# A change to a kernel

A Trainium2 kernel in raw Bass. Each change is traced through the code before it is run; then its result is given, and at the end why.

## The inputs

From the reference program:

~~~python
kernel_name = 'mk_adaln_d2_jaxref_r8_91f52a'
~~~

The reference program's inputs, by name, type and shape:

~~~text
L0_attn_hidden_states: float32 [2, 1024, 128]
L0_attn_w_q: float32 [1024, 128]
L0_attn_w_k: float32 [256, 128]
L0_attn_w_v: float32 [256, 128]
L0_attn_w_o: float32 [128, 1024]
L0_attn_w_kgen: float32 [3, 128]
L0_attn_b_kgen: float32 [3]
L0_attn_w_conv: float32 [128, 1, 3]
L0_attn_b_conv: float32 [128]
L0_ffn_norm_g: float32 [128]
L0_ffn_norm_b: float32 [128]
L0_ffn_slot_g: float32 [128]
L0_ffn_slot_b: float32 [128]
L0_ffn_scale: float32 [1]
L0_ffn_slot_embeds: float32 [16, 64, 128]
L0_ffn_Wg: float32 [16, 128, 256]
L0_ffn_bg: float32 [16, 256]
L0_ffn_Wu: float32 [16, 128, 256]
L0_ffn_bu: float32 [16, 256]
L0_ffn_Wd: float32 [16, 256, 128]
L0_ffn_bd: float32 [16, 128]
L0_c: float32 [2, 128]
L0_wmod: float32 [128, 768]
L1_attn_W_key: float32 [16, 128, 64]
L1_attn_W_query: float32 [16, 128, 64]
L1_attn_W_values: float32 [16, 128, 64]
L1_attn_W_output: float32 [16, 64, 128]
L1_attn_Bias_key: float32 [16, 64]
L1_attn_Bias_query: float32 [16, 64]
L1_attn_Bias_values: float32 [16, 64]
L1_attn_Bias_output: float32 [128]
L1_ffn_router_w: float32 [16, 128]
L1_ffn_gate_up_proj: float32 [16, 128, 256]
L1_ffn_down_proj: float32 [16, 128, 128]
L1_ffn_shared_gate_w: float32 [512, 128]
L1_ffn_shared_up_w: float32 [512, 128]
L1_ffn_shared_down_w: float32 [128, 512]
L1_c: float32 [2, 128]
L1_wmod: float32 [128, 768]
~~~

## The kernel

This version passes the check below. Parts that the changes do not touch are left out, as marked.

~~~python
from contextlib import ExitStack
import concourse.bass as bass
from concourse import mybir
from concourse.alu_op_type import AluOpType as ALU
F32 = mybir.dt.float32
FR = mybir.dt.float32r
BF16 = mybir.dt.bfloat16
I32 = mybir.dt.int32
ACT = mybir.ActivationFunctionType
AX = mybir.AxisListType.X
ds = bass.ds
P = 128
NB = 2
T = 1024
NT = T // P
BANK = 512
HALF = T // BANK
HD = 64
HEADS = 16
PAIRS = HEADS // 2
# ... lines 21 to 23 left out
NC = T // CHUNK
E0, F0, SLOTS = 16, 256, 64
E1, F1, SF = 16, 128, 512
QSCALE = HD ** -0.5
EPS_LN = 1e-5
EPS_MASK = 1e-10
# ... lines 30 to 36 stand in the diff
    CONST_AT[_name] = _at
    _at += _cols
CONST_TOTAL = _at
UNITS1 = E1 + SF // F1
LN_STEPS = 4
MOD_STEPS = 9
# ... lines 43 to 45 left out
def layer_program(nc, A, out):
    ctx = ExitStack()
    with ctx:
        def sb(name, shape, dt=F32):
            return ctx.enter_context(nc.sbuf_tensor(name, shape, dt))
        def sem(name):
            return ctx.enter_context(nc.semaphore(name))
        consts = sb("consts", [P, CONST_TOTAL])
        def const(name, lo=0, hi=None):
            at = CONST_AT[name]
            return consts[:, at + lo:at + (CONST_COLS[name] if hi is None else hi)]
        ident = const("ident")
        ident_b = sb("ident_b", [P, P], BF16)
        neg_b = sb("neg_b", [P, P], BF16)
        chunk_sum = const("chunk").rearrange("p (a c) -> p a c", a=4)
# ... lines 61 to 64 left out
        hT = sb("hT", [P, T + 2])
# ... lines 66 to 92 left out
        QA = [sb(f"QA{i}", [P, T], FR) for i in range(2)]
        QB = [sb(f"QB{i}", [P, T], FR) for i in range(2)]
# ... lines 95 to 101 left out
        E = EE[0]
        U = sb("U", [P, PAIRS, T])
# ... lines 104 to 107 left out
        spread = sb("spread", [P, T], FR)
# ... lines 109 to 118 left out
        key_rows = U[:, 6:8, :]
        gsign = U[:, 3, 0:4 * P].rearrange("p (l h d) -> p l h d", l=2, h=2)
        gabs = U[:, 3, 4 * P:8 * P].rearrange("p (l h d) -> p l h d", l=2, h=2)
        seT = sb("seT", [P, T])
        slot_aff = U[:, 2, 0:2 * P].rearrange("p (k d) -> p k d", k=2)
        norm_aff = sb("norm_aff", [P, 2, P])
        scale_b = sb("scale_b", [P, 1])
        xfT = U[:, 0, :]
        slT = U[:, 1, :]
        slot_tok = U[:, 2, :].rearrange("p (t d) -> p t d", t=NT)
        neg_rows = [att_in[0:1, :], Vlater[0:1, :, :, :].rearrange("p t h d -> p (t h d)")[:, 0:T]]
        Uf = U[:, :, :].rearrange("p n t -> p (n t)")
        u_at = [3 * T]
        def in_u(cols, rows=P):
# ... lines 133 to 135 left out
            return Uf[0:rows, at:at + cols]
# ... lines 137 to 145 left out
        gel = [EE[1][:, i, 0:P].rearrange("p (f s) -> p f s", f=2) for i in range(2)]
        act0 = [EE[1][:, i, P:2 * P].rearrange("p (f s) -> p f s", f=2) for i in range(2)]
        router = sb("router", [P, E1])
        lg = U[:, 3, 0 * P:1 * P].rearrange("p (t e) -> p t e", t=NT)
        top = sb("top", [P, NT])
        eq = U[:, 3, 1 * P:2 * P].rearrange("p (t e) -> p t e", t=NT)
# ... lines 152 to 161 stand in the diff
        ac1 = [E[:, 4 + i, :] for i in range(2)]
        wmod = U[:, 4:6, :].rearrange("p a b -> p (a b)")[:, 0:12 * P].rearrange("p (l n) -> p l n", l=2)
        wsh = E[:, 6:8, :].rearrange("p a b -> p (a b)")[:, 0:3 * SF]
        PS = ctx.enter_context(nc.psum_tensor("PS", [P, 8 * BANK], F32))
        def banks(first, cols=T, lo=0, rows=P):
            return PS[0:rows, first * BANK + lo:first * BANK + lo + cols]
# ... lines 168 to 171 left out
        s_out = sem("s_out")
        s_held = sem("s_held")
# ... lines 174 to 191 left out
        S = layer_sems("w_in proj_q q_hi q_lo proj_k k_hi k_lo proj_v v_out p1_full p1_max "
                       "m_both m_top mt_ps m_rows p2_full p2_f p2_exp u_full u_out o_full")
        s_full = sem("s_full")
# ... lines 195 to 201 left out
        p3_mul = sem("p3_mul")
        k_copy = sem("k_copy")
        v_copy = sem("v_copy")
        later = sem("later")
        f_exp = sem("f_exp")
# ... lines 207 to 210 left out
        den_out = sem("den_out")
# ... lines 212 to 224 left out
        xf_act = sem("xf_act")
        xd_full = sem("xd_full")
        xd_out = sem("xd_out")
        cb_full = sem("cb_full")
        xw_ones = sem("xw_ones")
        rt_full = sem("rt_full")
        rt_link = sem("rt_link")
        rt_sig_in = sem("rt_sig_in")
# ... lines 233 to 241 stand in the diff
        y_up = sem("y_up")
# ... lines 243 to 250 stand in the diff
            def __init__(self, eng, semaphore, base):
                self.eng, self.semaphore, self.base, self.n = eng, semaphore, base, 0
            def done(self, ins):
                ins.then_inc(self.semaphore, 1)
                self.n += 1
                self.eng.wait_ge(self.semaphore, self.base + self.n)
        def place(g, u):
            return (g, u) if u < GH else (g + 1, u - GH)
        def has_prev2(i, u):
            return not (isinstance(i, int) and i < 2)
        def run_heads(eng, head):
            head(0, 0, 0, has_prev=False, has_next=True, has_second=True, last=False)
            head(1, 0, 1, has_prev=True, has_next=True, has_second=True, last=False)
            with eng.Fori(0, GROUPS - 1) as g:
                for u in range(2, GH + 2):
                    head(g * GH + u, *place(g, u), has_prev=True, has_next=True, has_second=True, last=False)
            with eng.Fori(GROUPS - 1, GROUPS) as g:
                for u in range(2, GH):
                    head(g * GH + u, g, u, has_prev=True, has_next=u < GH - 1, has_second=u < GH - 2, last=True)
# ... lines 270 to 273 left out
        def _(sp):
            for dst, src in [(consts[:, :], A["consts"]), (conv_w[:, :], A["conv_w"]), (conv_b[:, :], A["conv_b"]),
                             (kgen_w[:, :], A["kgen_w"]), (kgen_b[:, :], A["kgen_b"].partition_broadcast(P)),
                             (bo1[:, :], A["bo1"]),
                             (bq[0:HD, :], A["bq1"]), (bq[HD:P, :], A["bq1"]), (bk[0:HD, :], A["bk1"]), (bk[HD:P, :], A["bk1"]),
                             (slot_aff[:, 0, :], A["slot_g"].partition_broadcast(P)),
                             (slot_aff[:, 1, :], A["slot_b"].partition_broadcast(P)),
                             (scale_b[:, :], A["scale"].partition_broadcast(P)),
                             (norm_aff[:, 0, :], A["norm_g"].partition_broadcast(P)),
                             (norm_aff[:, 1, :], A["norm_b"].partition_broadcast(P)),
                             (router[:, :], A["router"]), (key_rows, A["key_rows"]),
                             (x[:, :, :], A["slots"])]:
                sp.dma_start(dst, src).then_inc(s_const, 16)
            for q in start_at_one:
                sp.sem_inc(q, 1)
            sp.wait_ge(ln_out, 1)
            with sp.Fori(0, NB) as b:
                sp.wait_ge(s_out, 1 + b * 16)
                sp.dma_start(x[:, :, :], A["hidden"][ds(b, 1)].squeeze(0).rearrange("(t p) d -> p t d", p=P)).then_inc(s_x, 16)
                sp.dma_start(ccol[:, :], A["c"][ds(b, 1)].squeeze(0)).then_inc(s_c, 16)
                sp.dma_start(wmod[:, :, :], A["wmod"]).then_inc(s_c, 16)
                for L in range(2):
# ... lines 296 to 300 left out
                    sp.sem_inc(s_held, 1)
                    sp.wait_ge(S[1 - L]["proj_q"], q_used)
                    sp.sem_inc(s_held, 1)
                    sp.wait_ge(S[1 - L]["proj_k"], k_used)
                    sp.sem_inc(s_held, 1)
                    sp.wait_ge(S[1 - L]["o_full"], wo_used)
                    sp.sem_inc(s_held, 1)
                    sp.dma_start(wo[:, :, :], A[f"wo{L}"]).then_inc(S[L]["wo_in"], 16)
                    with sp.Fori(0, GROUPS) as g:
# ... lines 310 to 313 left out
                        sp.sem_inc(s_held, 1)
                        w_in = S[L]["w_in"]
                        for half in range(2):
                            cols = slice(half * HD, half * HD + HD)
                            sp.dma_start(wq_s[:, :, cols], A[f"wq{L}"][:, ds(g * 4, 4), :]).then_inc(w_in, 16)
                            if L == 0:
                                sp.dma_start(wk_s[:, 0, cols], A["wk0"][:, ds(g, 1), :].squeeze(1)).then_inc(w_in, 16)
                            else:
                                sp.dma_start(wk_s[:, :, cols], A["wk1"][:, ds(g * 4, 4), :]).then_inc(w_in, 16)
                        if L == 0:
                            sp.dma_start(wv_s[:, 0:HD], A["wv0"][:, ds(g * HD, HD)]).then_inc(w_in, 16)
                        else:
                            sp.dma_start(wv_s[:, :], A["wv1"][:, ds(g * 256, 256)]).then_inc(w_in, 16)
                            sp.dma_start(bv_s[:, :], A["bv1"][:, ds(g * 256, 256)]).then_inc(w_in, 16)
                    if L == 0:
                        with sp.Fori(0, E0 // 2) as j:
                            for i in range(2):
                                sp.wait_ge(S[0]["o_full"], 1 + b + 1)
                                sp.sem_inc(s_held, 1)
                                sp.wait_ge(xd_full, 1 + b * (E0 // 2) + j)
                                e = j * 2 + i
                                sp.dma_start(wg_s[i], A["Wg"][ds(e, 1)].squeeze(0)).then_inc(xw[i], 16)
                                sp.dma_start(wu_s[i], A["Wu"][ds(e, 1)].squeeze(0)).then_inc(xw[i], 16)
                                sp.dma_start(wd_s[i], A["Wd"][ds(e, 1)].squeeze(0).rearrange("(h p) d -> p h d", p=P)).then_inc(xw[i], 16)
                                sp.dma_start(bgu_s[i][:, :, :], A["bgu"][ds(e, 1)].squeeze(0)).then_inc(xw[i], 16)
                                sp.dma_start(bd_s[i][:, :], A["bd"][ds(e, 1)]).then_inc(xw[i], 16)
# ... lines 340 to 352 stand in the diff
        @block.tensor
        def _(pe):
            def transposed(src, m):
                for t in range(NT):
                    mm = pe.transpose(banks(0, P, t * P), src(t), ident)
                mm.then_inc(tr_ps, 1)
            def attention(L, b):
                s = S[L]
                x_in = att_in if L == 0 else hT[:, 1:T + 1]
# ... lines 362 to 364 left out
                b1_units = 2 * NT if L == 0 else NT + NT // 2
# ... lines 366 to 403 left out
                def maxima(i, g, u, units):
                    n = h0 + i
                    q = QB[u % 2]
                    k = KA[1 if u < 2 else 0] if L == 0 else KA[u % 2]
                    for x in units:
# ... lines 409 to 415 left out
                        if x >= 2:
                            pe.wait_ge(s["p1_max"], 1 + n * b1_units + x - 1)
# ... lines 418 to 424 left out
                def turn_maxima(n):
                    if L == 0:
                        pe.wait_ge(s["p1_max"], 1 + (n + 1) * b1_units)
                    else:
                        pe.wait_ge(s["m_top"], n + 1)
                    for t in range(NT):
                        src = mx[:, t, :] if L == 0 else mx1[:, t:t + 1]
                        mm = pe.transpose(banks(b1[0], P, t * P, rows=m_rows_n), src, ident)
                    mm.then_inc(s["mt_ps"], 1)
                def scores(n, u, t):
# ... lines 435 to 443 left out
                    for lo, hi in spans:
                        pe.matmul(banks(0, hi - lo, lo), KA[kk][:, t * P:(t + 1) * P], QA[par][:, lo:hi],
                                  start=True, stop=False)
                    for lo, hi in spans:
                        mm = pe.matmul(banks(0, hi - lo, lo), KB[kk][0:krows, t * P:(t + 1) * P],
                                       QB[par][0:krows, lo:hi], start=False, stop=True)
# ... lines 450 to 469 left out
                def chunk_weights(n, g, u, t, k_followed):
# ... lines 471 to 475 left out
                    else:
                        pe.wait_ge(p3_mul, 1 + n * NT + t)
# ... lines 478 to 483 left out
                def values0(n, g, u, t, k_followed):
                    if t == 0:
                        pe.wait_ge(s["u_out"], 1 + n)
                        if u == 1:
                            pe.wait_ge(v_copy, 1 + g0 + g + 1)
                        if k_followed:
                            pe.wait_ge(s["v_out"], 1 + g0 + g + 2)
                    pe.wait_ge(p3_mul, 1 + n * NT + t + 1)
# ... lines 492 to 497 left out
                def head0(i, g, u, has_prev, has_next, has_second, last):
# ... lines 499 to 502 left out
                    kf = u == GH - 1 and not last
                    pe.wait_ge(s["m_rows"], n + 1)
                    if has_next:
                        pe.wait_ge(s["q_hi"], 1 + n + 2)
                        pe.wait_ge(s["q_lo"], 1 + n + 2)
                    if u == 1:
                        pe.wait_ge(k_copy, 1 + g0 + g + 1)
                    for t in range(NT):
                        scores(n, u, t)
                        if has_next:
# ... lines 513 to 519 left out
                        if has_next:
# ... lines 521 to 535 left out
                    chunk_sums(n, u, 3).then_inc(s_full, 1)
                    if has_next:
                        turn_maxima(n + 1)
# ... lines 539 to 544 left out
                    if has_second:
                        if u2 == 0:
                            pe.wait_ge(k_copy, 1 + g0 + g2)
                            pe.wait_ge(p3_mul, 1 + n * NT)
                            project_k(u2)
                            pe.wait_ge(v_copy, 1 + g0 + g2)
                            pe.wait_ge(s["u_out"], 1 + n)
                            project_v(u2)
                def values1(n, u, t):
                    if t == 0:
                        pe.wait_ge(diag, n + 1)
                        pe.wait_ge(s["u_out"], 1 + n)
                        pe.wait_ge(den_out, 1 + n)
# ... lines 558 to 562 left out
                def values_masked(n, g, u):
                    pe.wait_ge(later, 1 + pair_of(g, u) + 1)
# ... lines 565 to 569 left out
                def head1(i, g, u, has_prev, has_next, has_second, last):
# ... lines 571 to 573 left out
                    g2, u2 = place(g, u + 2)
                    new_v = u % 2 == 1 and not (last and u == GH - 1)
                    pe.wait_ge(s["m_rows"], n + 1)
                    if has_prev:
                        pe.wait_ge(f_exp, 1 + n)
                    done = 0
# ... lines 580 to 588 stand in the diff
                            project_v(u1 if u1 else 0)
                        if has_prev:
                            values1(n - 1, up, t)
                        if t == NT - 2 and has_second:
                            if u2 == 0:
                                inputs_ready(g2)
                            if new_v:
                                pe.wait_ge(s["v_out"], 1 + pair_of(g, u) + 2)
# ... lines 597 to 609 stand in the diff
                inputs_ready(0)
                project_q(0)
                project_k(0)
                if L == 0:
                    project_v(0)
                parts_ready(h0, g0)
# ... lines 616 to 621 left out
                maxima(0, 0, 0, range(b1_units))
                turn_maxima(h0)
# ... lines 624 to 642 left out
                for t in range(NT):
                    for p in range(PAIRS):
                        mm = pe.matmul(banks(0, P, t * P), U[:, p, t * P:(t + 1) * P], wo[:, p, :],
# ... lines 646 to 649 left out
            def mixture(b):
                pe.wait_ge(tr_out, 1 + b * TR_CALLS + 2)
                for i in range(2 * NT):
                    kind, t = divmod(i, NT)
                    a, c = (xfT, seT) if kind == 0 else (seT, xfT)
                    first = 2 * (i % 2)
                    if i >= 2:
                        pe.wait_ge(lg_max, b * 2 * NT + i - 1)
                    for half in range(2):
                        mm = pe.matmul(banks(first + half, BANK), a[:, t * P:(t + 1) * P],
# ... lines 660 to 662 left out
                for kind in range(2):
                    for t in range(NT):
                        mm = pe.transpose(banks(4 + 2 * kind, P, t * P, rows=1), mxs[:, kind, t:t + 1], ident)
                mm.then_inc(nm_ps, 1)
                pe.wait_ge(nm_out, b + 1)
                def exponents(kind):
                    for t in range(NT):
                        i = kind * NT + t
                        a, c = (xfT, seT) if kind == 0 else (seT, xfT)
                        first = 2 * (i % 2)
                        if i >= 2:
                            pe.wait_ge(ex_out, b * 2 * NT + i - 1)
                        for half in range(2):
                            cols = slice(half * BANK, (half + 1) * BANK)
                            pe.matmul(banks(first + half, BANK), a[:, t * P:(t + 1) * P], c[:, cols],
                                      start=True, stop=False)
                            mm = pe.matmul(banks(first + half, BANK), ones_row[:, 0:P], neg_rows[1 - kind][:, cols],
# ... lines 680 to 692 left out
                with pe.Fori(0, E0 // 2) as j:
                    pe.wait_ge(tr_out, 1 + b * TR_CALLS + 3)
                    for i in range(2):
                        ex = (b * (E0 // 2) + j) * 2 + i
                        pe.wait_ge(xw[i], (b * (E0 // 2) + j + 1) * 80)
                        pe.wait_ge(xf_act, 1 + ex - i)
                        rhs = slT[:, ds((j * 2 + i) * SLOTS, SLOTS)]
# ... lines 700 to 704 left out
                    pe.wait_ge(xd_out, 1 + b * (E0 // 2) + j)
                    for i in range(2):
                        pe.wait_ge(xf_act, 1 + (b * (E0 // 2) + j) * 2 + i + 1)
# ... lines 708 to 711 left out
                    mm.then_inc(xd_full, 1)
                pe.wait_ge(xd_out, 1 + (b + 1) * (E0 // 2))
# ... lines 714 to 717 left out
                mm.then_inc(cb_full, 1)
            def experts(b):
                pe.wait_ge(tr_out, 1 + b * TR_CALLS + 5)
                for t in range(NT):
                    mm = pe.matmul(banks(2, E1, t * E1), hT[:, 1 + t * P:1 + (t + 1) * P], router[:, :],
                                   start=True, stop=True)
# ... lines 724 to 730 stand in the diff
                    pe.matmul(banks(6 + half, BANK), ones_row[:, 0:P], zero_row, start=True, stop=False,
                              skip_group_check=True)
                def gate_up(y, wg, wu, src):
                    pe.wait_ge(y_silu, 1 + y)
                    for half in range(2):
                        mm = pe.matmul(banks(2 + half, BANK), wg, src[:, half * BANK:(half + 1) * BANK],
                                       start=True, stop=True)
                    mm.then_inc(y_gate, 1)
                    pe.wait_ge(y_act, 1 + y)
                    for half in range(2):
                        mm = pe.matmul(banks(4 + half, BANK), wu, src[:, half * BANK:(half + 1) * BANK],
                                       start=True, stop=True)
                    mm.then_inc(y_up, 1)
                def down(y, a, w):
                    pe.wait_ge(y_act, 1 + y + 1)
                    for t in range(NT):
# ... lines 747 to 775 stand in the diff
                k = SF // F1 - 1
                down(y, ac1[k % 2], wsh[:, 2 * SF + k * P:2 * SF + (k + 1) * P])
            pe.wait_ge(s_const, 18 * 16)
            pe.wait_ge(s_prep, 3)
            pe.wait_ge(ln_out, 1)
            transposed(lambda t: xn[:, t, :], 0)
            with pe.Fori(0, NB) as b:
# ... lines 783 to 804 left out
        def _(act):
# ... lines 806 to 808 left out
            def attention(L, b):
# ... lines 810 to 812 left out
                def high_q(i, u):
                    n = h0 + i
                    act.wait_ge(s["proj_q"], 1 + n + 1)
                    if L == 0:
                        act.activation(QA[u % 2][:, :], banks(0), ACT.Copy)
                        act.activation(QB[u % 2][0:HD, :], banks(0, rows=HD), ACT.Copy).then_inc(s["q_hi"], 1)
                    else:
                        act.activation(QA[u % 2][:, :], banks(2), ACT.Identity, bias=bq[:, ds(i, 1)])
                        act.activation(QB[u % 2][0:HD, :], banks(2, rows=HD), ACT.Identity,
                                       bias=bq[0:HD, ds(i, 1)]).then_inc(s["q_hi"], 1)
                def high_k(i, g, u):
# ... lines 824 to 826 left out
                    else:
                        act.wait_ge(s["proj_k"], 1 + h0 + i + 1)
                        act.activation(KA[u % 2][:, :], banks(4), ACT.Identity, bias=bk[:, ds(i, 1)]).then_inc(s["k_hi"], 1)
# ... lines 830 to 838 left out
                def output(n, g, u):
                    act.wait_ge(s["u_full"], 1 + n + 1)
                    rows = slice(HD * (u % 2), HD * (u % 2) + HD)
                    if L == 0:
                        for half in range(2):
                            ins = act.activation(U[rows, ds(g * 2 + u // 2, 1), half * BANK:(half + 1) * BANK].squeeze(1),
                                                 PS[HD * half:HD * half + HD, 7 * BANK:8 * BANK], ACT.Copy)
                        ins.then_inc(s["u_out"], 1)
                    else:
                        act.activation(lnd[rows, :], PS[HD:P, 6 * BANK:8 * BANK], ACT.Copy).then_inc(den_out, 1)
                def inverse(n, u):
                    rows = slice(HD * (u % 2), HD * (u % 2) + HD)
                    act.wait_ge(den_out, 1 + n + 1)
                    act.activation(lnd[rows, :], lnd[rows, :], ACT.Ln).then_inc(u_ln, 1)
                    act.wait_ge(u_ln, n + 1)
                    act.activation(lnd[rows, :], lnd[rows, :], ACT.Exp, scale=-1.0).then_inc(u_inv, 1)
# ... lines 855 to 857 left out
                def head(i, g, u, has_prev, has_next, has_second, last):
# ... lines 859 to 861 left out
                    for t in range(NT):
# ... lines 863 to 870 left out
                        if L == 1 and t == 3 and u % 2 == 1 and not (last and u == GH - 1):
                            values_out(g * 2 + u // 2 + 1, 1 - u // 2)
                    if L == 0:
                        if has_second:
                            high_q(i + 2, u2)
                        act.wait_ge(s_full, 1 + n + 1)
# ... lines 877 to 882 left out
                    else:
                        act.wait_ge(s["p2_f"], n + 1)
                        act.activation(F[:, :], banks(0), ACT.Exp, bias=eps_col[:, 1:2], scale=QSCALE).then_inc(f_exp, 1)
# ... lines 886 to 907 left out
            with act.Fori(0, NB) as b:
# ... lines 909 to 921 left out
                with act.Fori(0, E0 // 2) as j:
# ... lines 923 to 927 left out
                    act.wait_ge(xd_full, 1 + b * (E0 // 2) + j + 1)
                    act.activation(eo[:, ds(j, 1), 0:P].squeeze(1), banks(2, P), ACT.Copy).then_inc(xd_out, 1)
                std_of(m + 3)
                attention(1, b)
                std_of(m + 4)
# ... lines 933 to 939 stand in the diff
                        silu(b * UNITS1 + j * 2 + i, i)
                for k in range(SF // F1):
                    silu(b * UNITS1 + E1 + k, k % 2)
        @block.vector
        def _(dve):
            def layernorm(src, dst, scale, shift, m):
# ... lines 946 to 948 left out
                step.done(ins)
                dve.sem_inc(s_held, 1)
# ... lines 951 to 954 left out
                step.done(dve.reciprocal(rstd[:, :], std[:, :]))
                for t in range(NT):
                    ins = dve.tensor_scalar(xn[:, t, :], src[:, t, :], mv[:, t, 0:1], rstd[:, t:t + 1],
                                            ALU.subtract, ALU.mult)
                step.done(ins)
                step.done(dve.tensor_tensor(xn[:, :, :], xn[:, :, :],
                                            scale.unsqueeze(1).to_broadcast([P, NT, P]), ALU.mult))
                dve.tensor_tensor(dst, xn[:, :, :], shift.unsqueeze(1).to_broadcast([P, NT, P]),
# ... lines 963 to 968 left out
            def residual(b, k, y, g):
                step = Chain(dve, res_link, b * 8 + 2 * k)
                step.done(dve.tensor_tensor(xn[:, :, :], y, g.unsqueeze(1).to_broadcast([P, NT, P]), ALU.mult))
                step.done(dve.tensor_tensor(x[:, :, :], x[:, :, :], xn[:, :, :], ALU.add))
            def tiles(ap):
                return ap.rearrange("p (t d) -> p t d", t=NT)
            def row_under_k(h, lo, hi, value):
                dve.tensor_scalar(KB[h][HD:HD + 1, lo:hi], consts[HD:HD + 1, 0:hi - lo], 0.0, value,
                                  ALU.mult, ALU.add)
            def modulation(b):
                dve.wait_ge(s_silu, b + 1)
                dve.tensor_copy(sc_b[:, :, :], scol[:, :].unsqueeze(2).to_broadcast([P, 2, P])).then_inc(s_scb, 1)
# ... lines 981 to 985 left out
                step.done(ins)
                parts = mod[:, :, :].rearrange("p l (h k d) -> p l h k d", h=2, k=3)
                step.done(dve.tensor_scalar(parts[:, 0, :, 1, :], parts[:, 0, :, 1, :], 1.0, None, ALU.add))
                step.done(dve.tensor_scalar(parts[:, 1, :, 1, :], parts[:, 1, :, 1, :], 1.0, None, ALU.add))
                for L in range(2):
                    dve.tensor_scalar(gsign[:, L, :, :], parts[:, L, :, 2, :], 0.0, 2.0, ALU.is_ge, ALU.mult)
                    step.done(dve.scalar_tensor_tensor(out=gabs[:, L, :, :], in0=parts[:, L, :, 2, :], scalar=-1.0,
                                                       in1=parts[:, L, :, 2, :], op0=ALU.mult, op1=ALU.max))
                step.done(dve.tensor_scalar(gabs, gabs, 0.25, None, ALU.max))
                for L in range(2):
                    ins = dve.scalar_tensor_tensor(out=parts[:, L, :, 2, :], in0=gsign[:, L, :, :], scalar=-1.0,
                                                   in1=gabs[:, L, :, :], op0=ALU.add, op1=ALU.mult)
                step.done(ins)
# ... lines 999 to 1002 left out
                step.done(dve.memset(hT[:, 0:1], 0.0))
                step.done(dve.memset(hT[:, T + 1:T + 2], 0.0))
                assert step.n == MOD_STEPS, step.n
            def convolution(b):
                step = Chain(dve, cv_link, b * CONV_STEPS)
                dve.wait_ge(tr_out, 1 + b * TR_CALLS + 1)
                step.done(dve.tensor_reduce(ctx_sum[:, :], hT[:, 1:T + 1], AX, ALU.add))
                step.done(dve.tensor_scalar(ctx_sum[:, :], ctx_sum[:, :], 1.0 / T, None, ALU.mult))
                dve.tensor_copy(ctx_b[:, :], ctx_sum[:, :].to_broadcast([P, P])).then_inc(cv_ctx, 1)
                step.done(dve.tensor_scalar(att_in[:, :], hT[:, 0:T], conv_w[:, 0:1], None, ALU.mult))
                for k in range(1, 3):
                    step.done(dve.scalar_tensor_tensor(out=att_in[:, :], in0=hT[:, k:k + T], scalar=conv_w[:, k:k + 1],
                                                       in1=att_in[:, :], op0=ALU.mult, op1=ALU.add))
# ... lines 1016 to 1018 left out
                step.done(dve.tensor_reduce(dsum[:, :], dsig[:, :], AX, ALU.add))
                step.done(dve.tensor_scalar(gate[:, :], dsum[:, :], 1.0 / 3.0, None, ALU.mult))
                dve.tensor_scalar(att_in[:, :], att_in[:, :], conv_b[:, 0:1], gate[:, 0:1],
                                  ALU.add, ALU.mult).then_inc(cv_out, 1)
                assert step.n == CONV_STEPS, step.n
            def attention(L, b):
# ... lines 1025 to 1028 left out
                b1_units = 2 * NT if L == 0 else NT + NT // 2
                def low_q(i, u):
                    n = h0 + i
                    dve.wait_ge(s["q_hi"], 1 + n + 1)
                    if L == 0:
                        dve.tensor_tensor(QA[u % 2][HD:P, :], PS[HD:P, 0:T], QA[u % 2][HD:P, :],
                                          ALU.subtract).then_inc(s["q_lo"], 1)
                    else:
                        dve.scalar_tensor_tensor(out=QA[u % 2][HD:P, :], in0=PS[HD:P, 2 * BANK:4 * BANK],
                                                 scalar=bq[HD:P, ds(i, 1)], in1=QA[u % 2][HD:P, :], op0=ALU.add,
                                                 op1=ALU.subtract).then_inc(s["q_lo"], 1)
                def low_k(i, g, u):
                    if L == 0:
                        dve.wait_ge(s["k_hi"], 1 + g0 + g + 1)
                        dve.tensor_tensor(KB[1][0:HD, :], banks(2, rows=HD), KA[1][0:HD, :],
                                          ALU.subtract).then_inc(s["k_lo"], 1)
                    else:
                        dve.wait_ge(s["k_hi"], 1 + h0 + i + 1)
                        dve.scalar_tensor_tensor(out=KB[u % 2][0:HD, :], in0=banks(4, rows=HD), scalar=bk[0:HD, ds(i, 1)],
                                                 in1=KA[u % 2][0:HD, :], op0=ALU.add,
                                                 op1=ALU.subtract).then_inc(s["k_lo"], 1)
                def maxima(n, units):
                    for x in units:
                        dve.wait_ge(s["p1_full"], n * b1_units + x + 1)
# ... lines 1053 to 1062 left out
                def maxima_rows(n, u):
                    if L == 1:
                        dve.wait_ge(s["p1_max"], 1 + (n + 1) * b1_units)
                        dve.tensor_reduce(mtop1[:, :], mrow1[:, :, :], AX, ALU.max).then_inc(s["m_both"], 1)
                        dve.wait_ge(s["m_both"], n + 1)
                        dve.tensor_tensor(mx1[:, :], mtop1[:, :], const("eps_row"), ALU.max).then_inc(s["m_top"], 1)
                    rows = NC if L == 0 else 1
                    dve.wait_ge(s["mt_ps"], n + 1)
                    dve.tensor_scalar(QB[u % 2][HD:HD + rows, :], banks(b1[0], rows=rows), -1.0, None,
                                      ALU.mult).then_inc(s["m_rows"], 1)
                def normaliser(n):
# ... lines 1074 to 1087 left out
                    dve.tensor_tensor(rp[:, :, :, CQ:2 * CQ], r1[:, :, :, :], rhi[:, :, :, :],
                                      ALU.subtract).then_inc(rp_out, 1)
                    assert step.n == NORM_STEPS, step.n
                def weigh(n, u, t):
                    dve.wait_ge(p3_full, n * NT + t + 1)
                    dve.tensor_tensor(EE[u % 2][:, t, :], EE[u % 2][:, t, :], banks(2), ALU.mult).then_inc(p3_mul, 1)
# ... lines 1094 to 1113 left out
                def output(n, g, u):
                    dve.wait_ge(s["u_full"], 1 + n + 1)
                    rows = slice(HD * (u % 2), HD * (u % 2) + HD)
                    dve.tensor_copy(U[rows, ds(g * 2 + u // 2, 1), :].squeeze(1), PS[0:HD, 6 * BANK:8 * BANK]
                                    ).then_inc(s["u_out"], 1)
                def normalise(n, g, u):
                    dve.wait_ge(s["u_out"], 1 + n + 1)
                    dve.sem_inc(s_held, 1)
                    dve.wait_ge(u_inv, n + 1)
                    rows = slice(HD * (u % 2), HD * (u % 2) + HD)
                    place_u = U[rows, ds(g * 2 + u // 2, 1), :].squeeze(1)
                    dve.tensor_tensor(place_u, place_u, lnd[rows, :], ALU.mult).then_inc(u_norm, 1)
                def head1(i, g, u, has_prev, has_next, has_second, last):
# ... lines 1127 to 1129 left out
                    if has_next:
# ... lines 1131 to 1133 left out
                    if has_next:
                        maxima(n + 1, range(4, b1_units))
                        maxima_rows(n + 1, u + 1)
                    dve.wait_ge(f_exp, 1 + n + 1)
                    dve.sem_inc(s_held, 1)
                    flat = EE[u % 2][:, :, :].rearrange("p t q -> p (t q)")
                    for t in range(NT):
                        at = t * (T + P)
                        ins = dve.copy_predicated(flat[:, at:at + P], const("mask").bitcast(I32),
# ... lines 1143 to 1152 left out
                maxima(h0, range(b1_units))
# ... lines 1154 to 1167 left out
            def mixture(b):
# ... lines 1169 to 1173 left out
                dve.tensor_scalar(neg_rows[0], banks(4, rows=1), -1.0, None, ALU.mult)
                dve.tensor_scalar(neg_rows[1], banks(6, rows=1), -1.0, None, ALU.mult).then_inc(nm_out, 1)
# ... lines 1176 to 1179 left out
                dve.tensor_tensor(slot_tok[:, :, :], wide[:, :, 0:P], rsl[:, :].unsqueeze(2).to_broadcast([P, NT, P]),
                                  ALU.mult).then_inc(sl_out, 1)
                evacuate(slT, 1 + b * TR_CALLS + 2)
                with dve.Fori(0, E0 // 2) as j:
                    for i in range(2):
                        dve.wait_ge(xf_gel, (b * (E0 // 2) + j) * 2 + i + 1)
                        for f in range(2):
                            ins = dve.scalar_tensor_tensor(out=act0[i][:, f, :], in0=banks(i, SLOTS, (2 + f) * SLOTS),
                                                           scalar=bgu_s[i][:, 1, f:f + 1], in1=gel[i][:, f, :],
                                                           op0=ALU.add, op1=ALU.mult)
                        ins.then_inc(xf_act, 1)
# ... lines 1191 to 1193 left out
                dve.tensor_tensor(xn[:, :, :], wide[:, :, 0:P], rsl[:, :].unsqueeze(2).to_broadcast([P, NT, P]),
                                  ALU.mult).then_inc(sl_link, 1)
                dve.wait_ge(sl_link, b * 3 + 3)
                residual(b, 1, xn[:, :, :], mod[:, 0, 5 * P:6 * P])
            def experts(b):
                step = Chain(dve, rt_link, b * ROUTE_STEPS)
                wide = [P, NT, E1]
                dve.wait_ge(rt_full, b + 1)
                step.done(dve.tensor_copy(lg[:, :, :], banks(2, NT * E1).rearrange("p (t e) -> p t e", t=NT)))
                dve.tensor_reduce(top[:, :], lg[:, :, :], AX, ALU.max).then_inc(rt_sig_in, 1)
                dve.wait_ge(rt_sig_in, b + 1)
                step.done(dve.tensor_tensor(eq[:, :, :], lg[:, :, :], top[:, :].unsqueeze(2).to_broadcast(wide),
                                            ALU.is_equal))
                step.done(dve.tensor_tensor(eq[:, :, :], eq[:, :, :],
                                            const("first").unsqueeze(1).to_broadcast(wide), ALU.mult))
                step.done(dve.tensor_reduce(best[:, :], eq[:, :, :], AX, ALU.max))
                step.done(dve.tensor_tensor(eq[:, :, :], eq[:, :, :], best[:, :].unsqueeze(2).to_broadcast(wide),
                                            ALU.is_equal))
# ... lines 1212 to 1230 stand in the diff
                residual(b, 3, tiles(banks(6)), mod[:, 1, 5 * P:6 * P])
            dve.memset(ones_row[:, :], 1.0)
            dve.memset(eps_col[:, 0:1], EPS_LN)
            dve.memset(eps_col[:, 1:2], EPS_MASK)
            dve.memset(V1[0][:, :, :, HD:P], 1.0)
            dve.memset(V1[1][:, :, :, HD:P], 1.0)
# ... lines 1237 to 1239 left out
            dve.tensor_copy(ident_b[:, :], ident)
            dve.tensor_copy(spread[:, :], key_rows[:, 0, :])
            for h in range(2):
                dve.tensor_copy(KB[h][HD:HD + NC, :], key_rows[HD:HD + NC, 1, :])
            dve.tensor_copy(neg_b[:, :], const("neg")).then_inc(s_prep, 1)
            dve.tensor_scalar(slot_aff[:, 0:2, :], slot_aff[:, 0:2, :], scale_b[:, 0:1], None,
                              ALU.mult).then_inc(s_prep, 1)
# ... lines 1247 to 1249 left out
            with dve.Fori(0, NB) as b:
# ... lines 1251 to 1255 left out
                evacuate(hT[:, 1:T + 1], r)
# ... lines 1257 to 1268 left out
                evacuate(hT[:, 1:T + 1], r + 3)
                attention(1, b)
                layernorm(x, xn[:, :, :], mod[:, 1, 4 * P:5 * P], mod[:, 1, 3 * P:4 * P], m + 4)
                evacuate(hT[:, 1:T + 1], r + 4)
                experts(b)
        @block.gpsimd
        def _(pool):
            with pool.Fori(0, NB) as b:
                with pool.Fori(0, GROUPS) as g:
# ... lines 1278 to 1281 left out
                    pool.wait_ge(s_full, 1 + n * GH)
                    pool.sem_inc(s_held, 1)
                    pool.tensor_copy(KA[0][:, :], KA[1][:, :])
                    pool.tensor_copy(KB[0][0:HD, :], KB[1][0:HD, :]).then_inc(k_copy, 1)
                    pool.wait_ge(s["v_out"], 1 + n + 1)
                    pool.wait_ge(s["u_full"], 1 + n * GH)
                    pool.sem_inc(s_held, 1)
                    pool.tensor_copy(V0[0][:, :, :], V0[1][:, :, :]).then_inc(v_copy, 1)
                with pool.Fori(0, PAIRS // 2) as g:
                    for i in range(2):
# ... lines 1292 to 1294 left out
                        for t in reversed(range(NT - 2)):
                            after = V1[i][:, t + 2, :, :] if t == NT - 3 else Vlater[:, t + 1, :, :]
                            ins = pool.tensor_tensor(Vlater[:, t, :, :], after, V1[i][:, t + 1, :, :], ALU.add)
# ... lines 1298 to 1300 left out
                        ins.then_inc(later, 1)
def const_array():
    import numpy as np
    c = np.zeros((P, CONST_TOTAL), np.float32)
    def put(name, a):
        c[:, CONST_AT[name]:CONST_AT[name] + CONST_COLS[name]] = a
    p = np.arange(P)[:, None]
    q = np.arange(P)[None, :]
# ... lines 1309 to 1314 stand in the diff
    put("eps_row", rows)
    a = np.arange(4)[None, :, None]
    col = np.arange(32)[None, None, :]
    put("chunk", (col == 2 * a + (np.arange(P) // CHUNK)[:, None, None]).reshape(P, 4 * 32))
    k = np.arange(T)[None, :]
# ... lines 1320 to 1334 stand in the diff
    a["wk0"] = g("L0_attn_w_k").T.reshape(P, GROUPS, HD)
    a["wv0"] = g("L0_attn_w_v").T
    a["wo0"] = g("L0_attn_w_o").T.reshape(PAIRS, P, P).transpose(1, 0, 2)
    a["kgen_w"] = g("L0_attn_w_kgen").T
    a["kgen_b"] = g("L0_attn_b_kgen")
# ... lines 1340 to 1346 left out
    a["bgu"] = np.stack([g("L0_ffn_bg").reshape(E0, 2, P), g("L0_ffn_bu").reshape(E0, 2, P)], 1).transpose(0, 3, 1, 2)
# ... lines 1348 to 1356 left out
    a["gate_up"] = g("L1_ffn_gate_up_proj")
    a["down"] = g("L1_ffn_down_proj")
    a["wsh"] = np.concatenate([g("L1_ffn_shared_gate_w").T, g("L1_ffn_shared_up_w").T,
                               g("L1_ffn_shared_down_w").T.reshape(SF // P, P, P).transpose(1, 0, 2).reshape(P, SF)], 1)
    return {n: np.ascontiguousarray(v) for n, v in a.items()}
def kernel(**inputs):
# ... lines 1363 to 1366 left out
    A = {n[3:]: nc.dram_tensor(n, a.shape, mybir.dt.from_np(a.dtype), kind="ExternalInput").ap()
         for n, a in arrays.items()}
    out = nc.dram_tensor("out_0", (NB, T, P), F32, kind="ExternalOutput").ap()
    layer_program(nc, A, out)
    r = _run(nc, [arrays], core_ids=[0])
    return r.results[0]["out_0"]
~~~

## The check

Each version is built for the chip and then run in the instruction-level simulator with its race detector on. The run must end, and the outputs must be finite and agree with the reference within bounds. A version can fail by a data race, a semaphore race, a deadlock, NaN or inf, wrong values, a read of memory that it has not written, or a refusal by the build. The simulator fills memory that was never written with NaN and refuses most reads of bytes that still belong to an earlier tile. The race detector takes semaphore waits and drains, with what follows from them, as order. Queue order serves between TensorE's matmuls and transposes, except in the row-tile case below; on another engine it does not order a compute instruction's write after an earlier compute instruction's read, whatever the distance. It also counts as data races, when nothing orders them, two engines on one PSUM bank and 32-partition quadrant, reads included; two matmuls from different row tiles of one tiling mode into one bank and quadrant; and two Pool instructions in which different Q7 cores both read or both write the same 16 partitions, the cores being counted from each operand's start partition. A wait on an engine's compute instruction covers its earlier compute instructions. Most reads of SBUF or PSUM bytes last written under another tensor's name are refused, padding included.

## Change 1, to the kernel above

~~~diff
--- before.py
+++ after.py
@@ -30,7 +30,7 @@
 EPS_TOTAL = 1e-9
 CQ = NC // 2
 CONST_COLS = {"ident": 128, "neg": 128, "mask": 128, "first": 16,
-              "eps_row": NT, "chunk": 4 * 32}
+              "expert": E1, "eps_row": NT, "chunk": 4 * 32}
 CONST_AT = {}
 _at = 0
 for _name, _cols in CONST_COLS.items():
@@ -152,10 +152,12 @@
         best = sb("best", [P, NT])
         sig = sb("sig", [P, NT])
         sc_tok = U[:, 3, 2 * P:3 * P].rearrange("p (t e) -> p t e", t=NT)
-        scT = U[0:E1, 0, :]
+        scT = QA[1][0:2 * E1, :]
+        sel1 = [QA[0][0:2 * E1, i * P:(i + 1) * P] for i in range(2)]
+        sc_hi = QB[0][:, 0:NT * E1].rearrange("p (t e) -> p t e", t=NT)
+        sc_parts = U[:, 3, 4 * P:6 * P].rearrange("p (t e) -> p t e", t=NT)
         wgu1 = [U[:, 1, i * 4 * P:i * 4 * P + 2 * P] for i in range(2)]
         wd1 = [U[:, 1, i * 4 * P + 2 * P:i * 4 * P + 3 * P] for i in range(2)]
-        sel1 = [U[0:E1, 1, i * 4 * P + 3 * P:(i + 1) * 4 * P] for i in range(2)]
         zero_row = U[0:1, 2, 0:BANK]
         xs1 = [E[:, i, :] for i in range(2)]
         sg1 = [E[:, 2 + i, :] for i in range(2)]
@@ -233,9 +235,12 @@
         rt_sig = sem("rt_sig")
         rt_out = sem("rt_out")
         rt_ps = sem("rt_ps")
+        sc_link = sem("sc_link")
         rt_T = sem("rt_T")
         yw = [sem(f"yw{i}") for i in range(2)]
         shw = sem("shw")
+        yd = [sem(f"yd{i}") for i in range(2)]
+        y_sel = sem("y_sel")
         y_sc = sem("y_sc")
         y_xs = sem("y_xs")
         y_gate = sem("y_gate")
@@ -243,8 +248,8 @@
         y_silu = sem("y_silu")
         y_act = sem("y_act")
         y_dn = sem("y_dn")
-        start_at_one = [s_out, s_full, xd_full, y_dn, p3_mul, f_exp, den_out, k_copy, v_copy, xf_act, xd_out, y_gate,
-                        y_silu, y_act, y_xs, later]
+        start_at_one = [s_out, s_full, xd_full, y_dn, p3_mul, f_exp, den_out, k_copy, v_copy, xf_act, xd_out, y_up,
+                        y_silu, y_act, later]
         start_at_one += [S[L][name] for L in range(2) for name in ("proj_v", "proj_q", "proj_k", "q_hi", "q_lo", "k_hi", "k_lo", "v_out", "p1_max",
                                                                "p2_exp", "o_full", "u_out", "u_full")]
         class Chain:
@@ -340,13 +345,20 @@
                     else:
                         sp.wait_ge(S[1]["o_full"], 1 + b + 1)
                         sp.dma_start(wsh, A["wsh"]).then_inc(shw, 16)
-                        with sp.Fori(0, E1 // 2) as j:
+                        def expert_weights(j, first):
                             for i in range(2):
-                                sp.wait_ge(y_gate, 1 + b * UNITS1 + j * 2 + i)
                                 e = j * 2 + i
+                                if not first:
+                                    sp.wait_ge(y_up, b * UNITS1 + e)
+                                    sp.sem_inc(s_held, 1)
                                 sp.dma_start(wgu1[i], A["gate_up"][ds(e, 1)].squeeze(0)).then_inc(yw[i], 16)
-                                sp.dma_start(wd1[i], A["down"][ds(e, 1)].squeeze(0)).then_inc(yw[i], 16)
-                                sp.dma_start(sel1[i], A["sel"][ds(e, 1)].squeeze(0)).then_inc(yw[i], 16)
+                                if not first:
+                                    sp.wait_ge(y_dn, b * UNITS1 + e)
+                                    sp.sem_inc(s_held, 1)
+                                sp.dma_start(wd1[i], A["down"][ds(e, 1)].squeeze(0)).then_inc(yd[i], 16)
+                        expert_weights(0, True)
+                        with sp.Fori(1, E1 // 2) as j:
+                            expert_weights(j, False)
                 sp.wait_ge(res_link, (b + 1) * 8)
                 sp.dma_start(out[ds(b, 1)].squeeze(0).rearrange("(t p) d -> p t d", p=P), x[:, :, :]).then_inc(s_out, 16)
             sp.wait_ge(s_out, 1 + NB * 16)
@@ -580,9 +592,9 @@
                     for t in range(NT):
                         scores(n, u, t)
                         if has_next:
-                            if t == 0:
+                            if t == 1:
                                 parts_ready(n + 1, None)
-                            todo = range(done, min(b1_units, done + 2))
+                            todo = range(done, min(b1_units, done + 2 * (t > 0)))
                             maxima(i + 1, g1, u1, todo)
                             done += len(todo)
                         if t == 3 and new_v:
@@ -597,13 +609,13 @@
                             project_q(u2)
                     if has_prev:
                         values_masked(n - 1, gp, up)
+                    if has_next:
+                        turn_maxima(n + 1)
                     pe.wait_ge(s["p2_exp"], 1 + (n + 1) * NT)
                     for half in range(2):
                         mm = pe.matmul(banks(half, BANK), KB[u % 2][HD:HD + 1, 0:P],
                                        QB[u % 2][HD:HD + 1, half * BANK:(half + 1) * BANK], start=True, stop=True)
                     mm.then_inc(s["p2_f"], 1)
-                    if has_next:
-                        turn_maxima(n + 1)
                     if has_second:
                         pe.wait_ge(s["m_rows"], n + 2)
                         project_k(u2)
@@ -724,7 +736,7 @@
                 mm.then_inc(rt_full, 1)
                 pe.wait_ge(rt_out, b + 1)
                 for t in range(NT):
-                    mm = pe.transpose(banks(4, P, t * P, rows=E1), sc_tok[:, t, :], ident)
+                    mm = pe.transpose(banks(4, P, t * P, rows=2 * E1), sc_parts[:, t, :], ident)
                 mm.then_inc(rt_ps, 1)
                 pe.wait_ge(rt_T, b + 1)
                 for half in range(2):
@@ -747,29 +759,35 @@
                         mm = pe.matmul(banks(6, P, t * P), a[:, t * P:(t + 1) * P], w, start=False, stop=False,
                                        skip_group_check=True)
                     mm.then_inc(y_dn, 1)
-                def routed(j, i):
-                    e = b * E1 + j * 2 + i
-                    y = b * UNITS1 + j * 2 + i
-                    pe.wait_ge(yw[i], (b * (E1 // 2) + j + 1) * 48)
-                    pe.wait_ge(y_xs, 1 + e)
+                def spread_score(e, i):
+                    pe.wait_ge(y_sel, b * E1 + e + 1)
                     for half in range(2):
                         mm = pe.matmul(banks(half, BANK), sel1[i], scT[:, half * BANK:(half + 1) * BANK],
                                        start=True, stop=True)
                     mm.then_inc(y_sc, 1)
-                    if i == 1 or not isinstance(j, int):
-                        down(y - 1, ac1[1 - i], wd1[1 - i])
-                    pe.wait_ge(y_xs, 1 + e + 1)
-                    gate_up(y, wgu1[i][:, 0:F1], wgu1[i][:, F1:2 * F1], xs1[i])
-                for i in range(2):
-                    routed(0, i)
-                with pe.Fori(1, E1 // 2) as j:
+                def routed(j, first=False, last=False):
                     for i in range(2):
-                        routed(j, i)
+                        e = j * 2 + i
+                        y = b * UNITS1 + e
+                        pe.wait_ge(y_xs, b * E1 + e + 1)
+                        if not (last and i == 1):
+                            spread_score(e + 1, 1 - i)
+                        pe.wait_ge(yw[i], (b * (E1 // 2) + j + 1) * 16)
+                        gate_up(y, wgu1[i][:, 0:F1], wgu1[i][:, F1:2 * F1], xs1[i])
+                        if not (first and i == 0):
+                            pe.wait_ge(yd[1 - i], (b * (E1 // 2) + j + i) * 16)
+                            down(y - 1, ac1[1 - i], wd1[1 - i])
+                spread_score(0, 0)
+                routed(0, first=True)
+                with pe.Fori(1, E1 // 2 - 1) as j:
+                    routed(j)
+                routed(E1 // 2 - 1, last=True)
                 pe.wait_ge(shw, (b + 1) * 16)
                 for k in range(SF // F1):
                     y = b * UNITS1 + E1 + k
                     gate_up(y, wsh[:, k * P:(k + 1) * P], wsh[:, SF + k * P:SF + (k + 1) * P], hT[:, 1:T + 1])
                     if k == 0:
+                        pe.wait_ge(yd[1], (b + 1) * (E1 // 2) * 16)
                         down(y - 1, ac1[1], wd1[1])
                     else:
                         down(y - 1, ac1[(k - 1) % 2], wsh[:, 2 * SF + (k - 1) * P:2 * SF + k * P])
@@ -933,7 +951,7 @@
                 act.wait_ge(rt_sig_in, b + 1)
                 act.activation(sig[:, :], top[:, :], ACT.Sigmoid).then_inc(rt_sig, 1)
                 def silu(y, i):
-                    act.wait_ge(y_gate, 1 + y + 1)
+                    act.wait_ge(y_gate, y + 1)
                     act.activation(sg1[i], banks(2), ACT.Silu).then_inc(y_silu, 1)
                 with act.Fori(0, E1 // 2) as j:
                     for i in range(2):
@@ -1212,19 +1230,39 @@
                 assert step.n == ROUTE_STEPS
                 dve.wait_ge(rt_sig, b + 1)
                 dve.tensor_tensor(sc_tok[:, :, :], eq[:, :, :], sig[:, :].unsqueeze(2).to_broadcast(wide),
-                                  ALU.mult).then_inc(rt_out, 1)
+                                  ALU.mult).then_inc(sc_link, 1)
+                dve.wait_ge(sc_link, b * 2 + 1)
+                dve.tensor_copy(sc_hi, sc_tok[:, :, :]).then_inc(sc_link, 1)
+                dve.wait_ge(sc_link, b * 2 + 2)
+                dve.tensor_copy(sc_parts[:, :, 0:E1], sc_hi)
+                dve.tensor_tensor(sc_parts[:, :, E1:2 * E1], sc_tok[:, :, :], sc_hi, ALU.subtract).then_inc(rt_out, 1)
+                def selector(e, i):
+                    dve.tensor_copy(sel1[i], const("expert")[0:2 * E1, ds(e, 1)].to_broadcast([2 * E1, P])
+                                    ).then_inc(y_sel, 1)
+                selector(0, 0)
+                selector(1, 1)
                 dve.wait_ge(rt_ps, b + 1)
                 dve.memset(zero_row, 0.0)
-                dve.tensor_copy(scT[:, :], banks(4, rows=E1)).then_inc(rt_T, 1)
+                dve.tensor_copy(scT[:, :], banks(4, rows=2 * E1)).then_inc(rt_T, 1)
                 def product(y, i):
-                    dve.wait_ge(y_up, y + 1)
+                    dve.wait_ge(y_up, 1 + y + 1)
                     dve.wait_ge(y_silu, 1 + y + 1)
                     dve.tensor_tensor(ac1[i], banks(4), sg1[i], ALU.mult).then_inc(y_act, 1)
-                with dve.Fori(0, E1 // 2) as j:
+                def scale_input(e, i):
+                    dve.wait_ge(y_sc, b * E1 + e + 1)
+                    dve.tensor_tensor(xs1[i], hT[:, 1:T + 1], banks(0), ALU.mult).then_inc(y_xs, 1)
+                def routed(j, last=False):
                     for i in range(2):
-                        dve.wait_ge(y_sc, b * E1 + j * 2 + i + 1)
-                        dve.tensor_tensor(xs1[i], hT[:, 1:T + 1], banks(0), ALU.mult).then_inc(y_xs, 1)
-                        product(b * UNITS1 + j * 2 + i, i)
+                        e = j * 2 + i
+                        if not (last and i == 1):
+                            scale_input(e + 1, 1 - i)
+                        if not last:
+                            selector(e + 2, i)
+                        product(b * UNITS1 + e, i)
+                scale_input(0, 0)
+                with dve.Fori(0, E1 // 2 - 1) as j:
+                    routed(j)
+                routed(E1 // 2 - 1, last=True)
                 for k in range(SF // F1):
                     product(b * UNITS1 + E1 + k, k % 2)
                 dve.wait_ge(y_dn, 1 + (b + 1) * UNITS1)
@@ -1309,6 +1347,7 @@
     put("ident", p == q)
     put("neg", np.where(q > p, -1e30, 0.0))
     put("mask", p > q)
+    put("expert", (p % E1 == np.arange(E1)[None, :]) & (p < 2 * E1))
     put("first", np.broadcast_to(E1 - np.arange(E1)[None, :], (P, E1)))
     rows = np.full((P, NT), EPS_MASK / QSCALE)
     rows[P - 1, NT - 1] = -3e38
@@ -1320,15 +1359,12 @@
     r = p % CQ
     spread = ((p % 32 < 2 * CQ) & (4 * (r // 2) + 2 * (p // 32 % 2) + r % 2 == k // CHUNK)).astype(np.float32)
     own_chunk = ((p - HD) == k // CHUNK).astype(np.float32)
-    sel = np.zeros((E1, E1, P), np.float32)
-    for e in range(E1):
-        sel[e, e, :] = 1.0
-    return c, sel, np.stack([spread, own_chunk], 1)
+    return c, np.stack([spread, own_chunk], 1)
 def host_arrays(inp):
     import numpy as np
     g = lambda n: np.asarray(inp[n])
-    c, sel, key_rows = const_array()
-    a = {"consts": c, "sel": sel, "key_rows": key_rows, "hidden": g("L0_attn_hidden_states")}
+    c, key_rows = const_array()
+    a = {"consts": c, "key_rows": key_rows, "hidden": g("L0_attn_hidden_states")}
     a["c"] = np.stack([g("L0_c"), g("L1_c")], -1)
     a["wmod"] = np.stack([g("L0_wmod"), g("L1_wmod")], 1)
     a["wq0"] = g("L0_attn_w_q").T.reshape(P, HEADS, HD)
~~~

### Trace

**Step 1. Hunks in order.**
- CONST_COLS gains "expert", 16 fp32 columns.
- scT moves to `QA[1][0:32]`, sel1 to `QA[0][0:32, 0:256]`. sc_hi is new in `QB[0][:, 0:128]`, sc_parts in `U[:, 3, 4P:6P]`.
- New semaphores: sc_link, yd[0..1], y_sel. start_at_one drops y_gate and y_xs and gains y_up.
- SP: expert loads gated by y_up and y_dn; selectors no longer loaded.
- PE attention, layer 1: maxima start at t = 1; turn_maxima precedes the p2_f matmuls.
- PE experts: 32-row transposes; scores one expert ahead; down after the next gate_up.
- ACT: silu waits `y_gate, y + 1`.
- DVE: score split into two parts, selector writes, scale_input one ahead.
- Host: "expert" constant, "sel" removed.

**Step 2. Constant and shapes.** `(p % E1 == arange) & (p < 2*E1)` gives [128, 16], matching the columns. It arrives by the consts DMA, so s_const stays at 18 transfers. Growth is 64 bytes per partition; the total cannot be formed. sc_parts is 8 × 32 = 256 columns = 2P, disjoint from lg, eq and sc_tok at 0..3P. Eight transposes of [128, 32] give 32 rows by 1024 columns, banks 4 and 5. scT takes exactly that shape.

**Step 3. Is the float32r arithmetic legal and accurate?** sel1 and scT are both FR tensors, each written by a VectorE copy under its own name. `sc_hi` holds the rounded score, and `sc_tok - sc_hi` the remainder. Selector column e has ones at rows e and e+16, so the matmul adds the two parts in fp32. The contraction is partitions 0:32 on both operands, and the output covers 128 rows in banks 0 and 1. Both SBUF inputs of the subtract start at partition 0. Nothing illegal appears.

**Step 4. Are the reused QA and QB bytes free?** Their last readers are layer-1 attention matmuls. VectorE reaches experts after evacuating transposes that PE issued after them, and PE finishes matmuls in order, as the Trainium skill's TensorE page says. In the next batch ACT writes QA and QB only after proj_q, a later PE matmul. VectorE's own read of sc_hi precedes rt_out, on which PE waited. QB rows from HD up are rewritten by m_rows before scores use them. Lines 1237 to 1239 are left out, so a one-time fill of QB cannot be excluded, but no printed line shows one.

**Step 5. Score chain on VectorE.** sc_tok increments sc_link to 2b+1, then the copy waits for 2b+1 and increments to 2b+2. The two sc_parts writes follow `wait_ge(sc_link, b*2+2)`. Only the second increments rt_out, and a wait on it covers the first. PE transposes after `rt_out, b+1`. Closed.

**Step 6. Selector counts.** selector(0), selector(1), then e+2 for e = 0..13 makes 16 per batch. spread_score(e) waits `b*16 + e + 1`; the last, e = 15, waits for 16 and gets it. Could selector(e+2, i) overwrite sel1[i] while spread_score(e) reads it? VectorE had passed scale_input(e), whose y_sc wait for e+1 means that matmul ended. At e = 0: scale_input(0), scale_input(1), then selector(2, 0). Safe.

**Step 7. PSUM banks 0 and 1, and xs1.** spread_score(e+1) follows `y_xs, b*16+e+1`, so VectorE has finished reading the scores of e. y_xs now starts at 0, and those counts agree. scale_input(e+1) writes xs1[1-i], last read by gate_up(e-1). VectorE has then passed product(e-1), which waits y_up ≥ 1+(e-1)+1, and y_up starts at 1: gate_up(e-1) is complete. At e = 7: scale_input(8) after product(6). Sound.

**Step 8. gate, silu, up, product.** y_gate starts at 0 and silu waits y+1: exactly gate y. sg1[i] reuse: gate y is issued after up(y-1)'s wait on y_act y, so product(y-2) is over. Bank 2 is guarded by y_silu, bank 4 by y_act. The first up also follows rt_T, so VectorE's read of bank 4 is over. ac1[i] rewritten by product(y) was read by down(y-2), which PE issues after gate_up(y-1) and before gate_up(y). The wait for up(y) therefore covers it.

**Step 9. Weight loads.** For e ≥ 2 the slot's last user is gate_up(e-2), after which y_up = 1 + b*18 + e - 1 = b*18+e (UNITS1 = 20 if taken as 16+4). That figure needs correcting: SF // F1 = 4, so UNITS1 = 20 and the value is b*20+e, which SP waits for. y_dn, started at 1, reaches the same value after down(e-2). PE's yw wait is 16(8b+j+1), one DMA per turn. For yd: at i = 1 down(2j) needs j+1 turns, `j + i` = j+1; at i = 0 down(2j-1) needs j. The final one waits 8(b+1) turns. No later DMA on a slot starts until its previous wait has passed and its user finished, so no count can be met by mixed increments. First loads follow o_full, after attention's last reads of U.

**Step 10. Can SP and PE lock?** SP order is wgu(e), wd(e), wgu(e+1). wd(e) waits for down(e-2), which PE issues after gate_up(e-1), needing only wgu(e-1), issued earlier. PE at e = 0: y_xs 1, spread(1), gate_up(0). At e = 1: y_xs 2, spread(2) with y_sel 3, gate_up(1), down(0). VectorE: scale_input(1), selector(2), product(0), scale_input(2). Each wait points to something already issued. At e = 14 spread(15) runs; at e = 15 none does, and scale_input matches. The shared units start with down(15).

**Step 11. Attention hunk.** Layer 1 has 12 units. At two per t from t = 1, they finish at t = 6, still before turn_maxima. At t = 6 maxima precede project_q. project_q fills banks 2 and 3, as high_q's `banks(2)` shows; do maxima use them? b1 is left out. project_k, into banks 4 and 5, waits on `m_rows, n+2`, whose producer reads `banks(b1[0])`, which suggests b1 is 4 and 5. On that reading there is no overlap.

**Step 12. turn_maxima before p2_f.** It waits m_top n+2. VectorE produces that before its `f_exp, 1+n+1` wait, so it does not need p2_f of head n. The m_rows write goes to QB[(u+1)%2] row HD, while p2_f reads QB[u%2]; the previous reader of the written row, head n-1's p2_f, precedes the transposes on PE. project_k still follows both. Lines 1131 to 1133 are left out; the waits in the printed lines form no cycle.

**Step 13. Weighing.** No printed line yields a fault. The riskiest new access is the selector rewrite of sel1 in QA[0] under a running score matmul, closed by `dve.wait_ge(y_sc, b * E1 + e + 1)`. The residual doubt lies in the left-out bank assignment and VectorE order of layer 1. The forecast is a pass.

Verdict before the run: it passes the check (chance of passing: 84 in 100).

### Result

The version passed the check.

## Why change 1 passed

A near version failed with a data race:

~~~text
PsumBankConflict: PSUM bank conflict (core 0): DVE READ(PS) and the earlier PE WRITE(PS) both use PSUM bank 0, partitions 0-31, and nothing orders them: the earlier instruction is PE instruction #3786 and engine DVE is only synchronized with PE instructions through #3785.
Prior Instruction I-4343 :  PE Matmult wait:S[y_sel]>=R[PE_tmp_415] out=[dt.float32@PS_set:[[4096, 128], [1, 512]]] in=[dt.float32r@QA1_set:[[1024, 32], [1, 512]], dt.float32r@QA0_set+128:[[1024, 32], [1, 128]]] start_tensor_calc=True stop_tensor_calc=True tile_size=(32, 128) tile_position=(0, 0) 
[cut]
~~~

From that version to this one:

~~~diff
--- before.py
+++ after.py
@@ -250,5 +250,5 @@
         y_dn = sem("y_dn")
         start_at_one = [s_out, s_full, xd_full, y_dn, p3_mul, f_exp, den_out, k_copy, v_copy, xf_act, xd_out, y_up,
-                        y_silu, y_act, y_xs, later]
+                        y_silu, y_act, later]
         start_at_one += [S[L][name] for L in range(2) for name in ("proj_v", "proj_q", "proj_k", "q_hi", "q_lo", "k_hi", "k_lo", "v_out", "p1_max",
                                                                "p2_exp", "o_full", "u_out", "u_full")]
~~~

The easiest place to break it was PSUM banks 0 and 1. `spread_score(e + 1, 1 - i)` now runs one expert ahead and overwrites the scores that `scale_input` reads from `banks(0)` for expert e. The guard is `pe.wait_ge(y_xs, b * E1 + e + 1)`. It means that e's read is over only if y_xs starts at 0, and this version drops it from `start_at_one`.

In the near version y_xs starts at 1. For b = 0, e = 0 the wait for 1 passes at once. PE then needs only y_sel ≥ 2, which `selector(1, 1)` has already supplied, and writes expert 1's scores.

The message shows this: the PE matmul waits on `y_sel`, its stationary operand is `QA0_set+128`, which is `sel1[1]`, and it writes bank 0 while DVE reads PS. DVE is synchronized only through #3785, one PE instruction short of #3786. The DVE instruction is not printed; it is likely the multiply in `scale_input(0, 0)`.

The rule is in the message, and the Trainium skill's PSUM page agrees: two engines on one bank and 32-partition quadrant must be ordered, reads included. The old kernel could start y_xs at 1 because its score matmul waited `1 + e` and its gate `1 + e + 1`.

The trace in hindsight. The forecast was right. Step 7 decided it: it matched `y_xs, b*16+e+1` with a semaphore that "now starts at 0". Step 9 first wrote "y_up = 1 + b*18 + e - 1"; UNITS1 is 16 + 512 // 128 = 20, so the value is b*20 + e, as the same step then said. Step 10 ends with "The shared units start with down(15)", which is false as an order: at k = 0 the printed code issues `gate_up` for the first shared unit, and only then waits on `yd[1]` and calls `down(y - 1, ac1[1], wd1[1])`. The other steps' numbers recount. Step 13 ranked the `sel1` rewrite as the riskiest, while the near version broke at step 7's place. Steps 4, 11 and 12 leaned on left-out lines, and step 11 guessed b1 as banks 4 and 5. The pass settles for the checker that no conflict arises there; it does not reveal b1, and it settles nothing about the chip.

To carry over. When a producer is moved one iteration ahead over a shared PSUM bank, recompute the semaphore's starting value together with the wait count: for the first trip, the wait must not be met before the reader of that bank has finished.
